# Masked cross-attention followed by a top-two mixture of eight experts

A Trainium2 kernel in raw Bass, and a series of changes to it. Each change is traced through the code, then its result is given.

The kernel attends from 4 batches of 128 tokens over 2048 keys: the last four key tiles always go through the grouped path, and the other twelve are streamed only when a flag word is above zero. Attention sums are turned back to token rows in the PSUM banks `BANK`, projected, centred, blended across the batches and stored in `xf`. Each token is then routed to two of eight experts through 160 slots per expert, four of them grid-based networks and four plain two-layer networks, and `ffn` is written once for a first round and again for overflow rounds. SP and Pool move slot rows and results through DRAM tables, PE does the matrix products and the transposes, and the vector and scalar engines evacuate PSUM and apply elementwise work. The large `arena` and the PSUM banks are reused under many names, and every order between engines comes from explicit counting semaphores.

## The inputs

The reference program's inputs, by name, type and shape:

~~~text
x: float32 [4, 128, 128]
ctx_1024: float32 [4, 2048, 128]
mask_BxSxS2_bk0: bool [4, 128, 2048]
L0_xattn_Wq: float32 [128, 128]
L0_xattn_bq: float32 [128]
L0_xattn_Wk: float32 [128, 128]
L0_xattn_bk: float32 [128]
L0_xattn_Wv: float32 [128, 128]
L0_xattn_bv: float32 [128]
L0_xattn_Wo: float32 [128, 128]
L0_xattn_bo: float32 [128]
L0_ffn_gate_W: float32 [128, 8]
L0_ffn_mlp_W1: float32 [4, 128, 512]
L0_ffn_mlp_b1: float32 [4, 512]
L0_ffn_mlp_W2: float32 [4, 512, 128]
L0_ffn_mlp_b2: float32 [4, 128]
L0_ffn_kan_ln_g0: float32 [4, 128]
L0_ffn_kan_ln_b0: float32 [4, 128]
L0_ffn_kan_sl_W0: float32 [4, 1024, 256]
L0_ffn_kan_sl_b0: float32 [4, 256]
L0_ffn_kan_ln_g1: float32 [4, 256]
L0_ffn_kan_ln_b1: float32 [4, 256]
L0_ffn_kan_sl_W1: float32 [4, 2048, 128]
L0_ffn_kan_sl_b1: float32 [4, 128]
~~~

## The kernel

This version passes the check below. Parts that the changes do not touch are left out, as marked.

~~~python
from contextlib import ExitStack
import concourse.bass as bass
from concourse import mybir
import numpy as np
F32 = mybir.dt.float32
I32 = mybir.dt.int32
U32 = mybir.dt.uint32
U8 = mybir.dt.uint8
BF16 = mybir.dt.bfloat16
ALU = mybir.AluOpType
ACT = mybir.ActivationFunctionType
AX = mybir.AxisListType.X
P = 128
B = 4
H = 8
HD = 16
VW = 32
KEYS = 2048
TILES = KEYS // P
TAIL = 4
HEAD = TILES - TAIL
CREDIT = 1
SBUFS = 3
EPS = 1e-5
NEG = 1e30
EX = 8
E2 = 4
G = 8
GRID = np.linspace(-1.2, 0.2, G).astype(np.float32)
F = 512
F2 = 256
SLOTS = 160
ROUNDS = 4
ROWS = SLOTS * ROUNDS
REST = SLOTS - P
SENT = 6
BQ, BK, G0, B0, SB0, G1, B1, SB1, MB2, MB1, BV, NV = 0, 1, 2, 6, 10, 18, 26, 34, 38, 42, 58, 59
C_ID, C_PM, C_FIRST, C_U, C_IOTA, C_EOFF, C_LT, NC = 0, 128, 136, 136, 264, 264 + SLOTS, 272 + SLOTS, 336 + SLOTS
def layer(nc, x, ctxT, mask, Wqkv, Wo, bo, gateW, KW0, KW1, MW1, MW2, vecs, consts, slots0, pairs0, tokens, out):
    slot_table = nc.dram_tensor("slot_table", [ROWS * EX, 4], U32, kind="Internal").ap()
    y_table = nc.dram_tensor("y_table", [2 * B * P + EX * SLOTS, P], F32, kind="Internal").ap()
    with ExitStack() as ctx:
        def sb(name, shape, dt=F32):
            return ctx.enter_context(nc.sbuf_tensor(name, shape, dt))
        def sem(name):
            return ctx.enter_context(nc.semaphore(name))
        cst = sb("cst", [P, NC])
# ... lines 48 to 139 left out
        ARENA = 31440
        arena = sb("arena", [P, ARENA])
        at = [0]
        def part(size, pattern=None, **kw):
            a = arena[:, at[0]:at[0] + size]
            at[0] += size
            return a.rearrange(pattern, **kw) if pattern else a
        S = part(SBUFS * H * TAIL * P, "p (u h k) -> p u h k", u=SBUFS, h=H)
        PT = part(4 * 4 * P, "p (u n) -> p u n", u=4)
        V = part(B * TAIL * H * VW, "p (b t h w) -> p b t h w", b=B, t=TAIL, h=H)
        QM = part(2 * B * P, "p (r b q) -> p r b q", r=2, b=B)
# ... lines 151 to 165 left out
        mask_i32 = mask_f.bitcast(I32).rearrange("p (b t w) -> p b t w", b=B, w=P // 4)
        h_mask_u8 = h_mask.bitcast(U8)
        oT = mask_f[:, 0:B * 256].rearrange("p (b n) -> p b n", b=B)
        on = S[:, 1, 0]
        onT = S[:, 1, 1]
        cxT = S[:, 1, 4]
        h_out = prod[:].rearrange("p (b u) d -> p b (u d)", b=B)
        spare = S[:, 1, 5:8].rearrange("p h (n d) -> p (h n) d", d=P)
        at[0] = 0
        T1 = part(2 * G * 2 * SLOTS, "p (u g c s) -> p u g c s", u=2, g=G, c=2)
        SQ1 = part(2 * G * 2 * (SLOTS + 1), "p (u g c s) -> p u g c s", u=2, g=G, c=2)
        hT = T1[:, 1].rearrange("p g c s -> p (g c s)").rearrange("p (m c s) -> p m c s", m=E2, c=4)
        T0 = T1[:, :, :, 0]
# ... lines 179 to 205 left out
        AA = ctx.enter_context(nc.psum_tensor("A", [P, 2048], F32))
        A = [AA[:, 0:1024], AA[:, 1024:2048]]
        BANK = [AA[:, j * 512:(j + 1) * 512] for j in range(4)]
        C = [ctx.enter_context(nc.psum_tensor(f"C{i}", [P, 512], F32)) for i in range(2)]
        D = [ctx.enter_context(nc.psum_tensor(f"D{i}", [P, 512], F32)) for i in range(2)]
        OV = D
        KV = [C, C, D, C]
        X = [C[0], C[1]]
        Z = [A[0][:, 0:512], A[0][:, 512:1024]]
        HID = [[a[:, 0:512], a[:, 512:1024]] for a in A]
        MEAN = A[1][:, 0:512]
        VAR = A[1][0:E2, 512:512 + SLOTS]
        Y = [d[:, 0:SLOTS + 1] for d in D]
        YN = X
# ... lines 220 to 308 left out
        pl = sem("pl")
        term_made = sem("term_made")
        rear_made = sem("rear_made")
        xf_rear = sem("xf_rear")
        xf_made = sem("xf_made")
        x2_made = sem("x2_made")
        lg_ready = sem("lg_ready")
        lg_exp = sem("lg_exp")
        upper16_made = sem("upper16_made")
        lower16_made = sem("lower16_made")
        sel_made = sem("sel_made")
        pos_made = sem("pos_made")
        totals_made = sem("totals_made")
# ... lines 322 to 367 left out
        FAR = float(1 << 20)
        def last_round_stored(eng, r):
            eng.wait_ge(round_stored, r)
        def tanh_bias(g):
            return float(-0.5 * GRID[g])
        block = ctx.enter_context(nc.Block())
        def tile_no(b, t):
            return b * TAIL + t
        GROUPED = 2 * B
        STREAMED = HEAD * B
        def load_word(eng):
            eng.wait_ge(word_made, 1)
            return eng.value_load(word_i[0:1, 0:1])
        def rows_kept(r, n):
            return (yn_kept_mlp if n < E2 else yn_kept_kan), r * E2 + n % E2 + 1
        @block.sync
        def _(sp):
# ... lines 385 to 403 left out
            with sp.If(word > 0):
                for b in range(B):
                    with sp.Fori(0, HEAD) as i:
                        sp.wait_ge(h_kv, CREDIT + i + HEAD * b)
                        sp.wait_ge(h_biased, CREDIT + i + HEAD * b)
                        sp.dma_start(h_ctx, ctxT[b, :, bass.ds(i * P, P)]).then_inc(h_in, 16)
                        sp.dma_start(h_mask_u8, mask[:, b, bass.ds(i * P, P)]).then_inc(h_in, 16)
                sp.wait_ge(h_in, 32 * STREAMED)
            sp.wait_ge(o_tok, B)
            sp.dma_start(kw1, KW1).then_inc(kw1_in, 16)
            def slots_of(row):
                for j, n in ((0, P), (1, REST)):
                    sp.dma_start(slot[0:n, j].rearrange("p e w -> p (e w)"),
                                 slot_table[bass.ds(row + j * P * EX, n * EX), :].rearrange("(p e) w -> p (e w)", e=EX)).then_inc(slots_in, 16)
            sp.wait_ge(slots_put, 32 * B)
            slots_of(0)
            sp.wait_ge(over_made, 1)
# ... lines 421 to 435 left out
        def _(pool):
# ... lines 437 to 449 left out
            for k, (lo, hi) in enumerate(((0, 1), (1, B))):
                pool.wait_ge(var_ready, hi)
                nc.gpsimd.tensor_scalar(vare[:, lo:hi], mv[:, lo:hi, 1], EPS, None, ALU.add).then_inc(eps_added, 1)
                pool.wait_ge(eps_added, k + 1)
                nc.gpsimd.tensor_tensor(rstd[:, lo:hi], vare[:, lo:hi], mhalf[:, lo:hi], ALU.pow).then_inc(rstd_made, 1)
# ... lines 455 to 457 left out
            for b in range(B):
                nc.gpsimd.tensor_scalar(mbias[:, b], mask_u8[:, b, HEAD * P:], NEG, -NEG, ALU.mult, ALU.add).then_inc(bias_made, 1)
            pool.wait_ge(wo_in, 32)
            for b in range(B):
                nc.gpsimd.tensor_tensor(xb[:, b], xs[:, b], bo_row[:], ALU.add).then_inc(xb_made, 1)
# ... lines 463 to 480 left out
            pool.wait_ge(dest_made, 1)
            for k in range(2):
                for i in range(B):
                    pool.indirect_dma_start(out=slot_table, out_offset=bass.IndirectOffsetOnAxis(ap=dest[:, k, i:i + 1], axis=0),
                                            in_=pair[:, k, i], in_offset=None).then_inc(slots_put, 16)
            pool.wait_ge(slots_in, 32)
            for e in range(SENT, EX):
                for j, n in ((0, P), (1, REST)):
                    nc.gpsimd.tensor_scalar(own_slot[0:n, e - SENT, j], token_row[0:n, :], token_of[0:n, j, e:e + 1], None, ALU.is_equal
                                            ).then_inc(own_slot_made, 1)
            def scatter_rows(n, stored):
                for j, m in ((0, P), (1, REST)):
                    pool.indirect_dma_start(out=y_table, out_offset=bass.IndirectOffsetOnAxis(ap=slot[0:m, j, n, 0:1], axis=0),
                                            in_=yn[0:m, n, j], in_offset=None).then_inc(stored, 16)
            pool.wait_ge(rows_cleared, 16)
            for n in range(SENT):
# ... lines 497 to 513 left out
        def _(act):
            act.dma_start(wqkv[:], Wqkv).then_inc(wqkv_in, 16)
            act.dma_start(cst[:, 0:C_FIRST], consts[:, 0:C_FIRST]).then_inc(ident_in, 16)
            act.dma_start(vec[:], vecs).then_inc(vec_in, 16)
            act.dma_start(wo[:], Wo).then_inc(wo_in, 16)
            act.dma_start(bo_row[:], bo.partition_broadcast(P)).then_inc(wo_in, 16)
            act.wait_ge(vec_in, 16)
            act.activation(warm[:], vec[:, 0:1], ACT.Exp)
# ... lines 522 to 529 left out
            def keep_keys_values(b):
                keep_keys(b)
                keep_values(b)
# ... lines 533 to 543 left out
            keep_keys_values(1)
            def shift(n, heads=(0, 1)):
                b, u = divmod(n, 2)
                act.wait_ge(heads_max, n + 1)
                for h in (4 * u + j for j in heads):
                    act.activation(S[:, b % SBUFS, h], S[:, b % SBUFS, h], ACT.Identity, bias=nmxb[:, b, h:h + 1], scale=1.0
                                   ).then_inc(shifted_act, 1)
# ... lines 551 to 565 left out
            with act.If(word > 0):
                with act.Fori(0, STREAMED) as i:
# ... lines 568 to 572 left out
                    act.wait_ge(h_shifted, i * 2 + 2)
                    act.activation(h_fall[:, 0, 0], h_fall[:, 0, 0], ACT.Exp).then_inc(h_probs, 1)
                    act.activation(h_S, h_S, ACT.Exp).then_inc(h_probs, 1)
                    for g in range(2):
                        act.wait_ge(h_T, i * 2 + g + 1)
                        act.activation(h_PT[:, g * 512:(g + 1) * 512], C[g][:, :], ACT.Copy).then_inc(h_Tkept, 1)
                act.wait_ge(h_both, 3)
                act.activation(h_fall[:], h_fall[:], ACT.Exp).then_inc(h_fallen, 1)
            def keep_onT(lo, hi):
# ... lines 582 to 639 left out
                def rows_out(n):
                    act.wait_ge(yn_made, r * EX + n + 1)
                    act.wait_ge(slots_in, r * 32 + 32)
                    act.activation(yn[:, n, 0], YN[n % 2][:, 0:P], ACT.Copy, scale=weight[:, 0, n:n + 1])
                    act.activation(yn[0:REST, n, 1], YN[n % 2][0:REST, P:2 * P], ACT.Copy, scale=weight[0:REST, 1, n:n + 1]
                                   ).then_inc(yn_kept_kan, 1)
# ... lines 646 to 670 left out
        def _(pe):
            mm = nc.tensor.matmul
            pe.sem_inc(h_kv, CREDIT)
            def keys(b):
                pe.wait_ge(ctx_in[b], 16)
                mm(KV[b][0][:, :], wk[:], ctx_t[:, b], start=True, stop=True).then_inc(kv_made, 1)
# ... lines 677 to 680 left out
            def features(b):
                pe.wait_ge(xn_made, b + 1)
                nc.tensor.transpose(D[0][:, b * P:(b + 1) * P] if b else BANK[0][:, 0:P], xn[:, b], ident).then_inc(xnT_made, 1)
# ... lines 684 to 706 left out
            def open_sums(b):
                mm(OV[b % 2][:, 0:256], zeros16[:, 0:P], zeros16[:, 0:256], start=True, stop=True, skip_group_check=True
                   ).then_inc(ov_zeroed, 1)
# ... lines 710 to 810 left out
            def to_features(b):
                pe.wait_ge(on_made, b + 1)
                nc.tensor.transpose(BANK[b][:, 256:256 + P], on[:, b * P:(b + 1) * P], ident).then_inc(onT_made, 1)
            def project(b):
                pe.wait_ge(onT_kept, max(1, b))
                mm(BANK[b][:, 0:P + 1], onT[:, b * P:(b + 1) * P], woc[:], start=True, stop=True).then_inc(proj_made, 1)
            def tile(m):
                transposes(m)
                mix(m - 2)
            pe.wait_ge(scores_kept, GROUPED)
            pe.wait_ge(woc_made, 1)
            to_queries(0)
            to_queries(1)
# ... lines 824 to 852 left out
            pe.wait_ge(cx_made, B)
            nc.tensor.transpose(C[1][:, 0:P], cx[:, B - 1, 0:P], ident).then_inc(cxT_made, 1)
            pe.wait_ge(cxT_kept, 2)
            mm(D[0][:, (B - 1) * EX:B * EX], cxT[:, (B - 1) * P:], gate[:], start=True, stop=True).then_inc(gates_made, 1)
# ... lines 857 to 866 left out
            for t in range(B):
                pe.wait_ge(term_made, 2 * t + 2)
                last = mm(BANK[2][:, 0:2 * P], ident, prod[:, 2 * t:2 * t + 2].rearrange("p s d -> p (s d)"), start=(t == 0), stop=(t == B - 1))
            last.then_inc(rear_made, 1)
            pe.wait_ge(row_w_made, 1)
            pe.wait_ge(spread_w_made, 1)
            def ffn(r, again):
                if again:
                    last_round_stored(pe, r)
                def gather(n):
                    if n >= 2:
                        pe.wait_ge(xe_kept, r * EX + n - 1)
                    for i in range(B):
                        pe.wait_ge(onehot_made, (r * EX + n) * B + i + 1)
                        if n == 0 and i < 2 and not again:
                            pe.wait_ge(xf_made, 2 * B - 1 + i)
                        if n == 0 and i == 2 and not again:
                            pe.wait_ge(xf_rear, 1)
                        last = mm(X[n % 2][:, 0:SLOTS], xf[:, i], onehot[:, n % 4, i], start=(i == 0), stop=(i == B - 1))
                    last.then_inc(gathered, 1)
                def layer0(n):
                    if n >= 2:
                        pe.wait_ge(z_kept, r * E2 + n - 1)
                    for c in range(2):
                        if c == 1 and n >= 2:
                            variances(n - 2)
                        for g in range(G):
                            if c == 0 and g % 4 == 0:
                                pe.wait_ge(sq0_made, r * 8 + 2 * n + g // 4 + 1)
                            last = mm(Z[n % 2][:, c * (SLOTS + 1):(c + 1) * (SLOTS + 1)], kw0[:, n, g, c * P:(c + 1) * P],
                                      SQ0[:, n % 2, g], start=(g == 0), stop=(g == G - 1))
                    last.then_inc(z_made, 1)
                def means(n):
                    pe.wait_ge(z_kept, r * E2 + n + 1)
                    if n:
                        pe.wait_ge(zd_made, r * E2 + n)
                    for c in range(2):
                        last = mm(MEAN[:, 0:SLOTS], mean_w[:], zs[:, n, c], start=(c == 0), stop=(c == 1))
                    last.then_inc(mean_made, 1)
                def variances(n):
                    pe.wait_ge(zq_made, r * E2 + n + 1)
                    for c in range(2):
                        last = mm(VAR, row_w[:, n], zq[:, n, c], start=(n == 0 and c == 0), stop=(n == E2 - 1 and c == 1))
                    if n == E2 - 1:
                        last.then_inc(vars_made, 1)
                def spread(n):
                    if n == 0:
                        pe.wait_ge(inverse_made, r + 1)
                        pe.wait_ge(xe_kept, r * EX + EX)
                    if n >= 2:
                        pe.wait_ge(scaled, r * E2 + n - 1)
                    mm(X[n % 2][:, 0:SLOTS], spread_w[:, n], rsd, start=True, stop=True).then_inc(spread_made, 1)
                def up(m):
                    pe.wait_ge(xe_kept, r * EX + E2 + m + 1)
                    if m == 1:
                        pe.wait_ge(vars_kept, r + 1)
                    for c in range(4):
                        if m >= 2 and c % 2 == 0:
                            pe.wait_ge(hid_kept, r * 16 + 4 * (m - 2) + c + 2)
                        last = mm(HID[m % 2][c // 2][:, c % 2 * SLOTS:(c % 2 + 1) * SLOTS], mw1[:, m, c * P:(c + 1) * P], xe[:, E2 + m],
                                  start=True, stop=True)
                        if c % 2:
                            last.then_inc(hid_made, 1)
                def down(m):
                    if m >= 2:
                        pe.wait_ge(yT_kept, r * EX + m - 1)
                    for c in range(4):
                        pe.wait_ge(hid_kept, r * 16 + 4 * m + c + 1)
                        last = mm(Y[m % 2][:, 0:SLOTS], mw2[:, m, c], hT[:, m, c], start=(c == 0), stop=(c == 3))
                    last.then_inc(y_made, 1)
# ... lines 937 to 947 left out
                def to_rows(n):
# ... lines 949 to 951 left out
                    else:
                        pe.wait_ge(scaled, r * E2 + E2)
                    nc.tensor.transpose(YN[n % 2][:, 0:P], yT[:, n % 2, 0:P], ident)
                    nc.tensor.transpose(YN[n % 2][0:REST, P:2 * P], yT[:, n % 2, P:SLOTS], ident).then_inc(yn_made, 1)
                gather(0)
                gather(1)
                for n in range(E2):
                    layer0(n)
                    if n:
                        means(n - 1)
                    gather(n + 2)
                means(3)
                variances(2)
                gather(6)
                variances(3)
                pe.wait_ge(z_kept, r * E2 + E2)
                up(0)
                gather(7)
                up(1)
                spread(0)
                spread(1)
                down(0)
                spread(2)
                spread(3)
                up(2)
                down(1)
                up(3)
                to_rows(0)
                down(2)
                to_rows(1)
                down(3)
# ... lines 983 to 1015 left out
        def _(dve):
# ... lines 1017 to 1020 left out
            def own(ins):
                count[0] += 1
                ins.then_inc(dv, 1)
            def own_done():
                dve.wait_ge(dv, count[0])
# ... lines 1026 to 1036 left out
            def normed(blocks):
                dve.wait_ge(rstd_made, 2 if blocks[0] else 1)
                for b in blocks:
                    v.tensor_scalar(xn[:, b], xs[:, b], mv[:, b, 0:1], rstd[:, b:b + 1], ALU.subtract, ALU.mult).then_inc(xn_made, 1)
            def keep_xnT(n, lo, hi):
                dve.wait_ge(xnT_made, hi)
                v.tensor_copy(xnT[:, lo * P:hi * P], (D[0] if lo else BANK[0])[:, lo * P:hi * P]).then_inc(xnT_kept, 1)
            dve.wait_ge(var_ready, 1)
            normed((0,))
            dve.wait_ge(vec_in, 16)
            dve.wait_ge(ident_in, 16)
            v.tensor_scalar(bq2[:], parity, vec[:, BQ:BQ + 1], None, ALU.mult).then_inc(bq_made, 1)
            keep_xnT(0, 0, 1)
            dve.wait_ge(var_ready, B)
            normed((1, 2, 3))
            keep_xnT(1, 1, B)
            def keep_scores(b, u):
                n = 2 * b + u
                dve.wait_ge(scores_made, n + 1)
                if u == 0:
                    dve.wait_ge(bias_made, b + 1)
                if b >= SBUFS:
                    dve.wait_ge(probsT_made, TAIL * (n - 2 * SBUFS + 1))
                    dve.wait_ge(shifted_dve, 2 * (n - 2 * SBUFS + 1))
                    dve.wait_ge(shifted_act, 2 * (n - 2 * SBUFS + 1))
                for j in range(4):
                    h = 4 * u + j
                    last = v.tensor_tensor_reduce(S[:, b % SBUFS, h], BANK[j], mbias[:, b], 1.0, -NEG, ALU.add, ALU.max, mx0[:, b, h:h + 1])
                last.then_inc(scores_kept, 1)
            def shift(b, u):
                n = 2 * b + u
                dve.wait_ge(scores_kept, n + 1)
                four = slice(4 * u, 4 * u + 4)
                v.tensor_scalar(nmxb[:, b, four], mx0[:, b, four], -1.0, None, ALU.mult).then_inc(heads_max, 1)
                dve.wait_ge(heads_max, n + 1)
                for h in (4 * u + 2, 4 * u + 3):
                    v.tensor_scalar(S[:, b % SBUFS, h], S[:, b % SBUFS, h], nmxb[:, b, h:h + 1], None, ALU.add).then_inc(shifted_dve, 1)
            def keep_sums(b):
                dve.wait_ge(mixed, 2 * TAIL * (b + 1))
                dve.wait_ge(ov_zeroed, b + 1)
                v.tensor_copy(oT[:, b], OV[b % 2][:, 0:256]).then_inc(oT_kept, 1)
# ... lines 1078 to 1088 left out
            own_done()
            v.tensor_scalar(flags[:], flags[:], 0.0, None, ALU.is_gt).then_inc(flags_made, 1)
            dve.wait_ge(flags_made, 1)
            own(v.tensor_tensor(notwipe[:], flags[:, 0], flags[:, 1], ALU.max))
# ... lines 1093 to 1105 left out
            keep_sums(1)
            dve.wait_ge(wo_in, 32)
            own(v.tensor_reduce(wsum_o[:], wo[:], AX, ALU.add))
            own_done()
            own(v.tensor_scalar(woc[:, P:], wsum_o[:], 1.0 / P, None, ALU.mult))
            own_done()
            v.tensor_scalar(woc[:, 0:P], wo[:], woc[:, P:], None, ALU.subtract).then_inc(woc_made, 1)
            keep_scores(3, 1)
            shift(3, 1)
            word = load_word(dve)
            def wide(ap, n):
                return ap.unsqueeze(2).broadcast_to([P, H, n])
            otok = AA[:, :].rearrange("p (b n) -> p b n", b=B)[:, :, 0:256].rearrange("p b (h w) -> p b h w", w=VW)
            def join_head(b):
                dve.wait_ge(o_tok, b + 1)
                v.tensor_tensor(otok[:, b], otok[:, b], wide(h_fall[:, 0, b], VW), ALU.mult).then_inc(h_joined, 1)
                dve.wait_ge(h_joined, 2 * b + 3)
                v.tensor_tensor(otok[:, b], otok[:, b], h_out[:, b].rearrange("p (h w) -> p h w", w=VW), ALU.add).then_inc(h_joined, 1)
                dve.wait_ge(h_joined, 2 * b + 4)
            with dve.If(word > 0):
                v.memset(h_out, 0.0).then_inc(h_queries, 1)
                for b in range(B):
                    done = HEAD * b
# ... lines 1129 to 1131 left out
                    with dve.Fori(0, HEAD) as i:
# ... lines 1133 to 1139 left out
                        dve.wait_ge(h_kept, i + done + 1)
                        v.tensor_reduce(mxt[:], h_S, AX, ALU.max).then_inc(h_max, 1)
                        dve.wait_ge(h_max, i + done + 1)
                        v.scalar_tensor_tensor(nmxt[:], mxt[:], -1.0, nmxh[:, b], ALU.mult, ALU.min).then_inc(h_bound, 1)
                        dve.wait_ge(h_bound, i * 2 + 2 * done + 1)
                        v.tensor_tensor(h_fall[:, 0, 0], nmxt[:], nmxh[:, b], ALU.subtract).then_inc(h_shifted, 1)
                        v.tensor_tensor(h_S, h_S, wide(nmxt[:], P), ALU.add).then_inc(h_shifted, 1)
                        dve.wait_ge(h_shifted, i * 2 + 2 * done + 1)
                        v.tensor_copy(nmxh[:, b], nmxt[:]).then_inc(h_bound, 1)
                        dve.wait_ge(h_mixed, i + done + 1)
                        v.tensor_copy(h_oT, OV[1][:, 0:256]).then_inc(h_oT_kept, 1)
                        dve.wait_ge(h_probs, i * 2 + 2 * done + 1)
                        v.tensor_tensor(mine, mine, wide(h_fall[:, 0, 0], VW), ALU.mult).then_inc(h_scaled, 1)
                        dve.wait_ge(h_scaled, i + done + 1)
                        dve.wait_ge(h_tok, i + done + 1)
                        v.tensor_tensor(mine, mine, C[0][:, 0:256].rearrange("p (h w) -> p h w", w=VW), ALU.add).then_inc(h_added, 1)
                        dve.wait_ge(h_added, CREDIT + i + done + 1)
                        dve.wait_ge(h_bound, i * 2 + 2 * done + 2)
                v.tensor_scalar(h_nm[:], mx0[:], -1.0, None, ALU.mult).then_inc(h_both, 1)
                dve.wait_ge(h_both, 1)
                v.tensor_tensor(h_nm[:], h_nm[:], nmxh[:], ALU.min).then_inc(h_joined, 1)
                dve.wait_ge(h_joined, 1)
                v.tensor_tensor(h_fall[:, 0], mx0[:], h_nm[:], ALU.add).then_inc(h_both, 1)
                v.tensor_tensor(h_fall[:, 1], h_nm[:], nmxh[:], ALU.subtract).then_inc(h_both, 1)
                dve.wait_ge(h_fallen, 1)
                outs = h_out.rearrange("p b (h w) -> p (b h) w", w=VW)
                v.tensor_tensor(outs, outs, h_fall[:, 1].rearrange("p b h -> p (b h)").unsqueeze(2).broadcast_to([P, B * H, VW]), ALU.mult
                                ).then_inc(h_joined, 1)
                dve.wait_ge(h_joined, 2)
            def divided(b):
                dve.wait_ge(o_tok, b + 1)
                with dve.If(word > 0):
                    join_head(b)
                own(v.reciprocal(rden[:, b], otok[:, b, :, HD]))
                own_done()
                v.tensor_tensor(on[:, b * P:(b + 1) * P].rearrange("p (h w) -> p h w", w=HD), otok[:, b, :, 0:HD],
                                rden[:, b].unsqueeze(2).broadcast_to([P, H, HD]), ALU.mult).then_inc(on_made, 1)
            def centred(b):
                dve.wait_ge(proj_made, b + 1)
                v.scalar_tensor_tensor(cx[:, b], BANK[b][:, 0:P + 1], notwipe[:, b:b + 1], xba[:, b], ALU.mult, ALU.add).then_inc(cx_made, 1)
            def products(*pairs):
                for s, t in pairs:
                    dve.wait_ge(cx_made, t + 1)
                    own(v.tensor_tensor_reduce(spare[:, s + t * (t + 1) // 2], cx[:, s, 0:P], cx[:, t, 0:P], 1.0, 0.0, ALU.mult, ALU.add, gram[:, s, t:t + 1]))
            dve.wait_ge(shifted_act, 8)
            divided(0)
            divided(1)
            dve.wait_ge(xb_made, B)
            own(v.tensor_reduce(xb_sum[:], xb[:], AX, ALU.add))
            own_done()
# ... lines 1190 to 1195 left out
            v.tensor_copy(lower16[:], cst[:, C_LT:C_LT + EX * EX]).then_inc(lower16_made, 1)
            v.tensor_copy(spread_w[:], ident[0:E2, 0:E2].unsqueeze(2).broadcast_to([E2, E2, P])).then_inc(spread_w_made, 1)
            own(v.tensor_scalar(hvec[:, 0:8], vec[:, G0:G0 + 8], 0.5, None, ALU.mult))
            own(v.tensor_scalar(hvec[:, 8:24], vec[:, G1:G1 + 16], 0.5, None, ALU.mult))
            own_done()
            centred(0)
            centred(1)
            products((0, 0), (0, 1), (1, 1))
            divided(2)
            centred(2)
            keep_sums(3)
            divided(3)
            products((0, 2), (1, 2), (2, 2))
            own_done()
            own(v.tensor_copy(gram[:, 1:3, 0], gram[:, 0, 1:3]))
            own(v.tensor_copy(gram[:, 2, 1:2], gram[:, 1, 2:3]))
            centred(3)
            products((3, 3))
            own_done()
            v.tensor_scalar(var1[:], gram[:].rearrange("p s t -> p (s t)")[:, 0::B + 1], 1.0 / P, EPS, ALU.mult, ALU.add).then_inc(var1_made, 1)
            products((0, 3), (1, 3), (2, 3))
            own_done()
            own(v.tensor_copy(gram[:, 3, 0:3], gram[:, 0:3, 3]))
            own_done()
            def by_row(ap):
                return ap.unsqueeze(2).broadcast_to([P, B, B])
            def by_column(ap):
                return ap.unsqueeze(1).broadcast_to([P, B, B])
            dve.wait_ge(rstd1_made, 1)
            own(v.tensor_tensor(gr[:], gram[:], by_column(rstd1[:]), ALU.mult))
            own_done()
            own(v.tensor_tensor(sc[:], gr[:], by_row(rstd1[:]), ALU.mult))
            own_done()
            own(v.tensor_reduce(scm[:], sc[:], AX, ALU.max))
            own_done()
            v.tensor_tensor(scd[:], sc[:], by_row(scm[:]), ALU.subtract).then_inc(sc_ready, 1)
            dve.wait_ge(sc_exp, 1)
            own(v.tensor_reduce(scs[:], sce[:], AX, ALU.add))
            own(v.tensor_tensor(ser[:], sce[:], by_column(rstd1[:]), ALU.mult))
            dve.wait_ge(dv, count[0] - 1)
            own(v.reciprocal(scr[:], scs[:]))
            own_done()
            own(v.tensor_tensor(ser[:], ser[:], by_row(scr[:]), ALU.mult))
# ... lines 1239 to 1246 left out
            own(v.tensor_reduce(lgr[:], gateq[:], AX, ALU.add))
            own_done()
            mine = lgr[:].unsqueeze(3).broadcast_to([P, B, EX, EX])
            other = lgr[:].unsqueeze(2).broadcast_to([P, B, EX, EX])
            dve.wait_ge(lower16_made, 1)
            own(v.tensor_tensor(cmp_eq[:], other, mine, ALU.is_equal))
            v.memset(SQ1[:, :, :, :, SLOTS:], 1.0).then_inc(sq_ones, 1)
            dve.wait_ge(quad_made, 1)
            own(v.tensor_reduce(var2[:, 0], quad[:, 1].rearrange("p s t u -> p s (t u)"), AX, ALU.add))
            own_done()
            v.tensor_scalar(var2[:, 1], var2[:, 0], 1.0 / P, EPS, ALU.mult, ALU.add).then_inc(var2_made, 1)
            own(v.tensor_tensor(cmp_gt[:], other, mine, ALU.is_gt))
            own(v.tensor_tensor(cmp_eq[:], cmp_eq[:], lower16[:].rearrange("p (a b) -> p a b", a=EX).unsqueeze(1).broadcast_to([P, B, EX, EX]), ALU.mult))
            own_done()
            own(v.tensor_tensor(cmp_gt[:], cmp_gt[:], cmp_eq[:], ALU.add))
            own_done()
            own(v.tensor_reduce(rank[:], cmp_gt[:], AX, ALU.add))
            own_done()
            v.tensor_scalar(sel[:], rank[:], 1.5, None, ALU.is_lt).then_inc(sel_made, 1)
            def blended(t):
                for s in range(2):
                    if t == 0:
                        ins = v.tensor_scalar(xf[:, s], cx[:, 0, 0:P], coef[:, s, 0:1], None, ALU.mult)
                    else:
                        dve.wait_ge(xf_made, 2 * t + s - 1)
                        ins = v.scalar_tensor_tensor(xf[:, s], cx[:, t, 0:P], coef[:, s, t:t + 1], xf[:, s], ALU.mult, ALU.add)
                    ins.then_inc(xf_made, 1)
            dve.wait_ge(coef_made, 1)
            blended(0)
# ... lines 1276 to 1282 left out
            own(v.scalar_tensor_tensor(rowid[:], pos, float(EX), eoff.unsqueeze(1).broadcast_to([P, B, EX]), ALU.mult, ALU.add))
            dve.wait_ge(sq_ones, 1)
            dve.wait_ge(rstd3_made, 1)
            def gate_logits():
# ... lines 1287 to 1290 left out
                own_done()
                v.tensor_tensor(lgd[:], lgs[:], lgm[:].unsqueeze(2).broadcast_to([P, B, EX]), ALU.subtract).then_inc(lg_ready, 1)
            def route_weights():
                dve.wait_ge(totals_made, 1)
                own(v.tensor_reduce(cmax[:], D[0][0:1, 64:64 + EX], AX, ALU.max))
                own_done()
                v.tensor_scalar(over_i[:], cmax[:], float(SLOTS), None, ALU.is_gt).then_inc(over_made, 1)
                own(v.scalar_tensor_tensor(dtmp[:, 0], sel[:], -FAR, rowid[:], ALU.mult, ALU.add))
                own(v.tensor_tensor(dtmp[:, 1], rowid[:], sel[:], ALU.mult))
# ... lines 1300 to 1320 left out
            def ffn(r, again, off):
                mine = [0]
                def step(ins):
                    mine[0] += 1
                    ins.then_inc(fv, 1)
                def step_done(back=0):
                    dve.wait_ge(fv, off + (mine[0] - back))
                if again:
                    last_round_stored(dve, r)
                    step(v.tensor_scalar(posm[:], posm[:], -float(SLOTS), None, ALU.add))
                    step_done()
                def choose(n):
                    e = E2 + n if n < E2 else n - E2
                    if n >= 4:
                        dve.wait_ge(gathered, r * EX + n - 3)
                    for i in range(B):
                        if n < E2:
                            ins = v.tensor_scalar(onehot[:, n % 4, i], iota1, posm[:, i, e:e + 1], rstd3[:, i:i + 1], ALU.is_equal, ALU.mult)
                        else:
                            ins = v.tensor_scalar(onehot[:, n % 4, i], iota1, posm[:, i, e:e + 1], None, ALU.is_equal)
                        ins.then_inc(onehot_made, 1)
                def keep_tokens(n):
                    dve.wait_ge(gathered, r * EX + n + 1)
                    if n < E2:
                        ins = v.tensor_scalar(xe[:, n], X[n % 2][:, 0:SLOTS], hvec[:, n:n + 1], hvec[:, 4 + n:5 + n],
                                              ALU.mult, ALU.add)
                    else:
                        ins = v.tensor_copy(xe[:, n], X[n % 2][:, 0:SLOTS])
                    ins.then_inc(xe_kept, 1)
                def squares0(n, gs=(0, 4)):
                    for g in gs:
                        dve.wait_ge(t0_made, r * 8 + 2 * n + g // 4 + 1)
                        if n >= 2 and g == 0:
                            dve.wait_ge(z_made, r * E2 + n - 1)
                        t = T0[:, n % 2, g:g + 4]
                        v.tensor_tensor(SQ0[:, n % 2, g:g + 4, 0:SLOTS], t, t, ALU.mult).then_inc(sq0_made, 1)
# ... lines 1357 to 1363 left out
                def centre(n):
                    dve.wait_ge(mean_made, r * E2 + n + 1)
                    v.tensor_tensor(zd[:, n], zs[:, n], MEAN[:, 0:SLOTS].unsqueeze(1).broadcast_to([P, 2, SLOTS]), ALU.subtract
                                    ).then_inc(zd_made, 1)
                    dve.wait_ge(zd_made, r * E2 + n + 1)
                    v.tensor_tensor(zq[:, n], zd[:, n], zd[:, n], ALU.mult).then_inc(zq_made, 1)
                def keep_vars():
                    dve.wait_ge(vars_made, r + 1)
                    v.tensor_scalar(var, VAR, EPS, None, ALU.add).then_inc(vars_kept, 1)
                def invert():
                    dve.wait_ge(std_made, r + 1)
                    v.reciprocal(rsd, var).then_inc(inverse_made, 1)
                def scale(n):
                    dve.wait_ge(spread_made, r * E2 + n + 1)
                    v.tensor_tensor(zq[:, n], zd[:, n], X[n % 2][:, 0:SLOTS].unsqueeze(1).broadcast_to([P, 2, SLOTS]), ALU.mult
                                    ).then_inc(scaled, 1)
                def affine(n):
                    dve.wait_ge(scaled, r * E2 + n + 1)
                    for c in range(2):
                        k = 2 * n + c
                        ins = v.tensor_scalar(zs[:, n, c], zq[:, n, c], hvec[:, 8 + k:9 + k], hvec[:, 16 + k:17 + k], ALU.mult, ALU.add)
                        if c == 0:
                            step(ins)
                        else:
                            step_done()
                            ins.then_inc(u1_made, 1)
                def squares1(n, gs=range(G)):
                    for g in gs[::2]:
                        dve.wait_ge(t1_made, r * 16 + 4 * n + g // 2 + 1)
                        if g == 0 and n >= 2:
                            dve.wait_ge(y_made, r * EX + E2 + n - 1)
                        if g == 0 and n == 0:
                            dve.wait_ge(z_made, r * E2 + E2)
                        for c in range(2):
                            t = T1[:, n % 2, g:g + 2, c]
                            ins = v.tensor_tensor(SQ1[:, n % 2, g:g + 2, c, 0:SLOTS], t, t, ALU.mult)
                        ins.then_inc(sq1_made, 1)
                def keep_y(n):
                    dve.wait_ge(y_made, r * EX + n + 1)
                    if n >= 2:
                        dve.wait_ge(yn_made, r * EX + n - 1)
                    y = Y[n % 2]
                    if n < E2:
                        v.tensor_scalar(yT[:, n % 2], y[:, 0:SLOTS], vec[:, MB2 + n:MB2 + n + 1], None, ALU.add).then_inc(yT_kept, 1)
                    else:
                        k = n - E2
                        step(v.tensor_tensor(cy[:, k:k + 1], y[:, SLOTS:SLOTS + 1], vec[:, SB1 + k:SB1 + k + 1], ALU.add))
                        step_done()
                        v.tensor_scalar(yT[:, n % 2], y[:, 0:SLOTS], -1.0, cy[:, k:k + 1], ALU.mult, ALU.add).then_inc(yT_kept, 1)
                def rows_out(n):
                    dve.wait_ge(yn_made, r * EX + n + 1)
                    dve.wait_ge(slots_in, r * 32 + 32)
                    v.tensor_scalar(yn[:, n, 0], YN[n % 2][:, 0:P], weight[:, 0, n:n + 1], None, ALU.mult)
                    v.tensor_scalar(yn[0:REST, n, 1], YN[n % 2][0:REST, P:2 * P], weight[0:REST, 1, n:n + 1], None, ALU.mult
                                    ).then_inc(yn_kept_mlp, 1)
# ... lines 1419 to 1431 left out
                for n in range(E2):
                    keep_z(n)
                    if n:
                        centre(n - 1)
                    keep_tokens(n + 2)
                    if n + 2 < E2:
                        squares0(n + 2)
                    if n < 3:
                        choose(n + 4)
                    if n == 2:
                        choose(7)
                centre(3)
                keep_tokens(6)
                keep_vars()
                invert()
                keep_tokens(7)
                scale(0)
                scale(1)
                affine(0)
                scale(2)
                scale(3)
                affine(1)
                keep_y(0)
                keep_y(1)
                rows_out(0)
                affine(2)
                keep_y(2)
                rows_out(1)
                squares1(0, range(0, 2))
                keep_y(3)
                rows_out(2)
                squares1(0, range(2, 8))
                affine(3)
                squares1(1)
                rows_out(3)
                keep_y(4)
                squares1(2)
                keep_y(5)
                squares1(3)
                keep_y(6)
                keep_y(7)
                return mine[0]
            own_done()
            steps = ffn(0, False, 0)
            over = dve.value_load(over_i[0:1, 0:1])
            x2_flat = x2[:].rearrange("p b d -> p (b d)")
            x2_halves = x2[:].rearrange("p (u b) d -> p u (b d)", u=2)
# ... lines 1479 to 1507 left out
    c[:, C_LT:C_LT + EX * EX] = (e[None, :] < e[:, None]).reshape(-1)
    return c
def slot_rows(row, token):
    r = np.zeros((len(row), 4), np.uint32)
    r[:, 0] = row
    r[:, 2] = np.asarray(token, np.float32).view(np.uint32)
    return r
def arrays_of(i):
    def a(name):
        return np.asarray(i[name])
    order = np.arange(P).reshape(2, 4, HD).transpose(1, 0, 2).reshape(P)
    rows = [a("L0_xattn_bq")[order].reshape(1, P), a("L0_xattn_bk")[order].reshape(1, P), a("L0_ffn_kan_ln_g0"), a("L0_ffn_kan_ln_b0"),
            a("L0_ffn_kan_sl_b0").reshape(-1, P), a("L0_ffn_kan_ln_g1").reshape(-1, P), a("L0_ffn_kan_ln_b1").reshape(-1, P),
            a("L0_ffn_kan_sl_b1"), a("L0_ffn_mlp_b2"), a("L0_ffn_mlp_b1").reshape(-1, P),
            a("L0_xattn_bv").reshape(1, P)]
    return {
        "x": a("x").transpose(1, 0, 2),
        "ctxT": a("ctx_1024").transpose(0, 2, 1),
        "mask": a("mask_BxSxS2_bk0").transpose(1, 0, 2),
        "Wqkv": np.stack([a("L0_xattn_Wq")[:, order], a("L0_xattn_Wk")[:, order], a("L0_xattn_Wv")], 1),
        "Wo": a("L0_xattn_Wo"),
        "bo": a("L0_xattn_bo"),
        "gateW": a("L0_ffn_gate_W"),
        "KW0": a("L0_ffn_kan_sl_W0").reshape(E2, P, G, F2).transpose(1, 0, 2, 3),
        "KW1": a("L0_ffn_kan_sl_W1").reshape(E2, 2, P, G, P).transpose(2, 0, 1, 3, 4),
        "MW1": a("L0_ffn_mlp_W1").transpose(1, 0, 2),
        "MW2": a("L0_ffn_mlp_W2").reshape(E2, 4, P, P).transpose(2, 0, 1, 3),
        "vecs": np.concatenate(rows, 0).T,
        "consts": constants(),
        "slots0": slot_rows(2 * B * P + np.arange(ROWS * EX) % (EX * SLOTS), np.full(ROWS * EX, -1.0)),
        "pairs0": slot_rows(np.arange(2 * B * P).reshape(2, P, B).transpose(0, 2, 1).reshape(-1), np.arange(2 * B * P) % (B * P)).reshape(2, B, P, 4).transpose(2, 0, 1, 3),
        "tokens": np.arange(B * P, dtype=np.float32).reshape(1, B * P),
    }
def build(nc, arrays):
    args = []
    for name, value in arrays.items():
        args.append(nc.dram_tensor(name, value.shape, mybir.dt.from_np(value.dtype), kind="ExternalInput").ap())
    out = nc.dram_tensor("out", (B, P, P), F32, kind="ExternalOutput").ap()
# ... lines 1546 to 1556 left out
~~~

## The check

Each version is built for the chip and then run in the instruction-level simulator with its race detector on. The run must end, and the outputs must be finite and agree with the reference within bounds. A version can fail by a data race (a PSUM bank conflict among them), a semaphore race, a deadlock, NaN or inf, wrong values, a read of memory that it has not written, or a refusal by the build. The simulator fills memory that was never written with NaN and refuses most reads of bytes that still belong to an earlier tile.

## Change 1, to the kernel above

~~~diff
--- before.py
+++ after.py
@@ -34,10 +34,12 @@
 ROWS = SLOTS * ROUNDS
 REST = SLOTS - P
 SENT = 6
+FETCH = 6
 BQ, BK, G0, B0, SB0, G1, B1, SB1, MB2, MB1, BV, NV = 0, 1, 2, 6, 10, 18, 26, 34, 38, 42, 58, 59
 C_ID, C_PM, C_FIRST, C_U, C_IOTA, C_EOFF, C_LT, NC = 0, 128, 136, 136, 264, 264 + SLOTS, 272 + SLOTS, 336 + SLOTS
 def layer(nc, x, ctxT, mask, Wqkv, Wo, bo, gateW, KW0, KW1, MW1, MW2, vecs, consts, slots0, pairs0, tokens, out):
     slot_table = nc.dram_tensor("slot_table", [ROWS * EX, 4], U32, kind="Internal").ap()
+    x_table = nc.dram_tensor("x_table", [B * P, P], F32, kind="Internal").ap()
     y_table = nc.dram_tensor("y_table", [2 * B * P + EX * SLOTS, P], F32, kind="Internal").ap()
     with ExitStack() as ctx:
         def sb(name, shape, dt=F32):
@@ -169,6 +171,7 @@
         on = S[:, 1, 0]
         onT = S[:, 1, 1]
         cxT = S[:, 1, 4]
+        fetched = prod[:, 0:2 * (EX - FETCH)].rearrange("p (e j) d -> p e j d", j=2)
         h_out = prod[:].rearrange("p (b u) d -> p b (u d)", b=B)
         spare = S[:, 1, 5:8].rearrange("p h (n d) -> p (h n) d", d=P)
         at[0] = 0
@@ -312,6 +315,8 @@
         xf_rear = sem("xf_rear")
         xf_made = sem("xf_made")
         x2_made = sem("x2_made")
+        xf_stored = sem("xf_stored")
+        fetched_in = sem("fetched_in")
         lg_ready = sem("lg_ready")
         lg_exp = sem("lg_exp")
         upper16_made = sem("upper16_made")
@@ -411,6 +416,9 @@
                 sp.wait_ge(h_in, 32 * STREAMED)
             sp.wait_ge(o_tok, B)
             sp.dma_start(kw1, KW1).then_inc(kw1_in, 16)
+            sp.wait_ge(xf_made, 8)
+            sp.wait_ge(xf_rear, 1)
+            sp.dma_start(x_table.rearrange("(b p) d -> p b d", p=P), xf[:]).then_inc(xf_stored, 16)
             def slots_of(row):
                 for j, n in ((0, P), (1, REST)):
                     sp.dma_start(slot[0:n, j].rearrange("p e w -> p (e w)"),
@@ -484,6 +492,12 @@
                     pool.indirect_dma_start(out=slot_table, out_offset=bass.IndirectOffsetOnAxis(ap=dest[:, k, i:i + 1], axis=0),
                                             in_=pair[:, k, i], in_offset=None).then_inc(slots_put, 16)
             pool.wait_ge(slots_in, 32)
+            pool.wait_ge(xf_stored, 16)
+            pool.wait_ge(rear_made, 1)
+            for n in range(FETCH, EX):
+                for j, m in ((0, P), (1, REST)):
+                    pool.indirect_dma_start(out=fetched[0:m, n - FETCH, j], out_offset=None, in_=x_table,
+                                            in_offset=bass.IndirectOffsetOnAxis(ap=slot[0:m, j, n - E2, 3:4], axis=0)).then_inc(fetched_in, 16)
             for e in range(SENT, EX):
                 for j, n in ((0, P), (1, REST)):
                     nc.gpsimd.tensor_scalar(own_slot[0:n, e - SENT, j], token_row[0:n, :], token_of[0:n, j, e:e + 1], None, ALU.is_equal
@@ -877,13 +891,18 @@
                     if n >= 2:
                         pe.wait_ge(xe_kept, r * EX + n - 1)
                     for i in range(B):
-                        pe.wait_ge(onehot_made, (r * EX + n) * B + i + 1)
+                        pe.wait_ge(onehot_made, (r * EX + n) * B + i + 1 - (B * (EX - FETCH) if again else 0))
                         if n == 0 and i < 2 and not again:
                             pe.wait_ge(xf_made, 2 * B - 1 + i)
                         if n == 0 and i == 2 and not again:
                             pe.wait_ge(xf_rear, 1)
                         last = mm(X[n % 2][:, 0:SLOTS], xf[:, i], onehot[:, n % 4, i], start=(i == 0), stop=(i == B - 1))
                     last.then_inc(gathered, 1)
+                def fetch(n):
+                    pe.wait_ge(scaled, n - E2 + 1)
+                    pe.wait_ge(fetched_in, 32 * (n - FETCH + 1))
+                    nc.tensor.transpose(X[n % 2][:, 0:P], fetched[:, n - FETCH, 0], ident)
+                    nc.tensor.transpose(X[n % 2][:, P:SLOTS], fetched[0:REST, n - FETCH, 1], ident[0:REST, 0:REST]).then_inc(gathered, 1)
                 def layer0(n):
                     if n >= 2:
                         pe.wait_ge(z_kept, r * E2 + n - 1)
@@ -912,7 +931,7 @@
                 def spread(n):
                     if n == 0:
                         pe.wait_ge(inverse_made, r + 1)
-                        pe.wait_ge(xe_kept, r * EX + EX)
+                        pe.wait_ge(xe_kept, r * EX + EX if again else FETCH)
                     if n >= 2:
                         pe.wait_ge(scaled, r * E2 + n - 1)
                     mm(X[n % 2][:, 0:SLOTS], spread_w[:, n], rsd, start=True, stop=True).then_inc(spread_made, 1)
@@ -962,17 +981,22 @@
                     gather(n + 2)
                 means(3)
                 variances(2)
-                gather(6)
+                if again:
+                    gather(6)
                 variances(3)
                 pe.wait_ge(z_kept, r * E2 + E2)
                 up(0)
-                gather(7)
+                if again:
+                    gather(7)
                 up(1)
                 spread(0)
                 spread(1)
                 down(0)
                 spread(2)
                 spread(3)
+                if not again:
+                    fetch(6)
+                    fetch(7)
                 up(2)
                 down(1)
                 up(3)
@@ -1436,20 +1460,25 @@
                     keep_tokens(n + 2)
                     if n + 2 < E2:
                         squares0(n + 2)
-                    if n < 3:
+                    if n < (3 if again else 2):
                         choose(n + 4)
-                    if n == 2:
+                    if n == 2 and again:
                         choose(7)
                 centre(3)
-                keep_tokens(6)
+                if again:
+                    keep_tokens(6)
                 keep_vars()
                 invert()
-                keep_tokens(7)
+                if again:
+                    keep_tokens(7)
                 scale(0)
                 scale(1)
                 affine(0)
                 scale(2)
                 scale(3)
+                if not again:
+                    keep_tokens(6)
+                    keep_tokens(7)
                 affine(1)
                 keep_y(0)
                 keep_y(1)
@@ -1511,6 +1540,7 @@
     r = np.zeros((len(row), 4), np.uint32)
     r[:, 0] = row
     r[:, 2] = np.asarray(token, np.float32).view(np.uint32)
+    r[:, 3] = np.maximum(token, 0)
     return r
 def arrays_of(i):
     def a(name):
~~~

In the first round the tokens of experts 2 and 3 (`gather(6)` and `gather(7)`) are fetched by indirect DMA from a new `x_table` and transposed, replacing their one-hot gathers. Two things are to be checked: whether `fetched_in` reaching 32 shows that both of expert 2's DMAs have landed while expert 3's are in flight, and whether `prod` is free when `fetched` is written.

The Pool loop `for n in range(FETCH, EX)` issues four indirect DMAs into `fetched`, two for expert 2 and then two for expert 3. Each ends in `.then_inc(fetched_in, 16)`, and no wait stands between them. `fetch(6)` waits on `32 * (n - FETCH + 1)`, which is 32; `fetch(7)` waits for 64, the full total.

The Trainium skill, page "DMA: Bandwidth & Descriptors", states that the 16 increments come one from each engine as its share lands, and that early increments of a later DMA on the same semaphore can fill an earlier one's count. Sixteen from the first DMA, ten from the second and six from the third make 32, with six engines' shares of `fetched[0:REST, 0, 1]` still missing.

`fetched` is `prod[:, 0:4]`. Four matmuls read all eight blocks of `prod`, the last increments `rear_made`, and Pool waits for that before the loop, so the buffer is free. The wait for 32, however, identifies no fixed pair of DMAs, and expert 2's transposes may read rows that have not arrived.

Verdict: it fails with a semaphore race.

Result: the version failed with a semaphore race.

~~~text
SemaphoreRace: PE (I-1775) waits for semaphore $199 fetched_in >= 32, which can be met by Pool (I-288) (incremented it to 16), Pool (I-291) (incremented it to 32) and also by Pool (I-294) (incremented it to 48), Pool (I-297) (incremented it to 64): on hardware the wait may pass after either.
~~~

## Change 2, to the kernel above

~~~diff
--- before.py
+++ after.py
@@ -34,10 +34,12 @@
 ROWS = SLOTS * ROUNDS
 REST = SLOTS - P
 SENT = 6
+FETCH = 6
 BQ, BK, G0, B0, SB0, G1, B1, SB1, MB2, MB1, BV, NV = 0, 1, 2, 6, 10, 18, 26, 34, 38, 42, 58, 59
 C_ID, C_PM, C_FIRST, C_U, C_IOTA, C_EOFF, C_LT, NC = 0, 128, 136, 136, 264, 264 + SLOTS, 272 + SLOTS, 336 + SLOTS
 def layer(nc, x, ctxT, mask, Wqkv, Wo, bo, gateW, KW0, KW1, MW1, MW2, vecs, consts, slots0, pairs0, tokens, out):
     slot_table = nc.dram_tensor("slot_table", [ROWS * EX, 4], U32, kind="Internal").ap()
+    x_table = nc.dram_tensor("x_table", [B * P, P], F32, kind="Internal").ap()
     y_table = nc.dram_tensor("y_table", [2 * B * P + EX * SLOTS, P], F32, kind="Internal").ap()
     with ExitStack() as ctx:
         def sb(name, shape, dt=F32):
@@ -169,6 +171,7 @@
         on = S[:, 1, 0]
         onT = S[:, 1, 1]
         cxT = S[:, 1, 4]
+        fetched = prod[:, 0:2 * (EX - FETCH)].rearrange("p (e j) d -> p e j d", j=2)
         h_out = prod[:].rearrange("p (b u) d -> p b (u d)", b=B)
         spare = S[:, 1, 5:8].rearrange("p h (n d) -> p (h n) d", d=P)
         at[0] = 0
@@ -312,6 +315,8 @@
         xf_rear = sem("xf_rear")
         xf_made = sem("xf_made")
         x2_made = sem("x2_made")
+        xf_stored = sem("xf_stored")
+        fetched_in = [sem(f"fetched_in{k}") for k in range(EX - FETCH)]
         lg_ready = sem("lg_ready")
         lg_exp = sem("lg_exp")
         upper16_made = sem("upper16_made")
@@ -411,6 +416,9 @@
                 sp.wait_ge(h_in, 32 * STREAMED)
             sp.wait_ge(o_tok, B)
             sp.dma_start(kw1, KW1).then_inc(kw1_in, 16)
+            sp.wait_ge(xf_made, 8)
+            sp.wait_ge(xf_rear, 1)
+            sp.dma_start(x_table.rearrange("(b p) d -> p b d", p=P), xf[:]).then_inc(xf_stored, 16)
             def slots_of(row):
                 for j, n in ((0, P), (1, REST)):
                     sp.dma_start(slot[0:n, j].rearrange("p e w -> p (e w)"),
@@ -484,6 +492,12 @@
                     pool.indirect_dma_start(out=slot_table, out_offset=bass.IndirectOffsetOnAxis(ap=dest[:, k, i:i + 1], axis=0),
                                             in_=pair[:, k, i], in_offset=None).then_inc(slots_put, 16)
             pool.wait_ge(slots_in, 32)
+            pool.wait_ge(xf_stored, 16)
+            pool.wait_ge(rear_made, 1)
+            for n in range(FETCH, EX):
+                for j, m in ((0, P), (1, REST)):
+                    pool.indirect_dma_start(out=fetched[0:m, n - FETCH, j], out_offset=None, in_=x_table,
+                                            in_offset=bass.IndirectOffsetOnAxis(ap=slot[0:m, j, n - E2, 3:4], axis=0)).then_inc(fetched_in[n - FETCH], 16)
             for e in range(SENT, EX):
                 for j, n in ((0, P), (1, REST)):
                     nc.gpsimd.tensor_scalar(own_slot[0:n, e - SENT, j], token_row[0:n, :], token_of[0:n, j, e:e + 1], None, ALU.is_equal
@@ -877,13 +891,18 @@
                     if n >= 2:
                         pe.wait_ge(xe_kept, r * EX + n - 1)
                     for i in range(B):
-                        pe.wait_ge(onehot_made, (r * EX + n) * B + i + 1)
+                        pe.wait_ge(onehot_made, (r * EX + n) * B + i + 1 - (B * (EX - FETCH) if again else 0))
                         if n == 0 and i < 2 and not again:
                             pe.wait_ge(xf_made, 2 * B - 1 + i)
                         if n == 0 and i == 2 and not again:
                             pe.wait_ge(xf_rear, 1)
                         last = mm(X[n % 2][:, 0:SLOTS], xf[:, i], onehot[:, n % 4, i], start=(i == 0), stop=(i == B - 1))
                     last.then_inc(gathered, 1)
+                def fetch(n):
+                    pe.wait_ge(scaled, n - E2 + 1)
+                    pe.wait_ge(fetched_in[n - FETCH], 32)
+                    nc.tensor.transpose(X[n % 2][:, 0:P], fetched[:, n - FETCH, 0], ident)
+                    nc.tensor.transpose(X[n % 2][:, P:SLOTS], fetched[0:REST, n - FETCH, 1], ident[0:REST, 0:REST]).then_inc(gathered, 1)
                 def layer0(n):
                     if n >= 2:
                         pe.wait_ge(z_kept, r * E2 + n - 1)
@@ -912,7 +931,7 @@
                 def spread(n):
                     if n == 0:
                         pe.wait_ge(inverse_made, r + 1)
-                        pe.wait_ge(xe_kept, r * EX + EX)
+                        pe.wait_ge(xe_kept, r * EX + EX if again else FETCH)
                     if n >= 2:
                         pe.wait_ge(scaled, r * E2 + n - 1)
                     mm(X[n % 2][:, 0:SLOTS], spread_w[:, n], rsd, start=True, stop=True).then_inc(spread_made, 1)
@@ -962,17 +981,22 @@
                     gather(n + 2)
                 means(3)
                 variances(2)
-                gather(6)
+                if again:
+                    gather(6)
                 variances(3)
                 pe.wait_ge(z_kept, r * E2 + E2)
                 up(0)
-                gather(7)
+                if again:
+                    gather(7)
                 up(1)
                 spread(0)
                 spread(1)
                 down(0)
                 spread(2)
                 spread(3)
+                if not again:
+                    fetch(6)
+                    fetch(7)
                 up(2)
                 down(1)
                 up(3)
@@ -1436,20 +1460,25 @@
                     keep_tokens(n + 2)
                     if n + 2 < E2:
                         squares0(n + 2)
-                    if n < 3:
+                    if n < (3 if again else 2):
                         choose(n + 4)
-                    if n == 2:
+                    if n == 2 and again:
                         choose(7)
                 centre(3)
-                keep_tokens(6)
+                if again:
+                    keep_tokens(6)
                 keep_vars()
                 invert()
-                keep_tokens(7)
+                if again:
+                    keep_tokens(7)
                 scale(0)
                 scale(1)
                 affine(0)
                 scale(2)
                 scale(3)
+                if not again:
+                    keep_tokens(6)
+                    keep_tokens(7)
                 affine(1)
                 keep_y(0)
                 keep_y(1)
@@ -1511,6 +1540,7 @@
     r = np.zeros((len(row), 4), np.uint32)
     r[:, 0] = row
     r[:, 2] = np.asarray(token, np.float32).view(np.uint32)
+    r[:, 3] = np.maximum(token, 0)
     return r
 def arrays_of(i):
     def a(name):
~~~

In the first round the tokens of experts 2 and 3 (`gather(6)` and `gather(7)`) come by indirect DMA from a new `x_table`, with one `fetched_in` semaphore per expert, and are transposed into `X`. Two things are to be checked: whether all accesses to `prod` are ordered before the DMAs that write `fetched`, and whether the waits on `onehot_made`, `gathered` and `xe_kept` match the new counts and order.

`fetched` is `prod[:, 0:4]`. The four matmuls that read `prod[:, 2 * t:2 * t + 2]` wait for `term_made` up to 8, and the last one increments `rear_made`. The Trainium skill, page "TensorE: Matmul & The Clock Gate", says matmuls complete in program order, so `pool.wait_ge(rear_made, 1)` covers all four reads. `join_head` reads `prod` as `h_out`; the vector engine waits `h_joined` at `2 * b + 4` before going on to `blended`, whose `xf_made` at 8 precedes `xf_stored`, also awaited by Pool.

In the first round `choose` runs for six experts, 24 increments, and the last `gather(5)` wait is 24. A later round starts at `32 * r - 8`, which is 24 plus 32 per completed repeat. `spread(0)` waits for `xe_kept` at 6, the calls made by then. `fetch(6)` and `fetch(7)` follow `spread(3)`, wait for `scaled` at 3 and 4, and raise `gathered` to 7 and 8 for the moved `keep_tokens`. `up(2)` and `up(3)` wait for `xe_kept` at 7 and 8, so `X` is read out before `to_rows(0)` reuses it.

Verdict: it passes the check.

Result: the version passed the check.

## Change 3, to the kernel above

~~~diff
--- before.py
+++ after.py
@@ -1155,14 +1155,14 @@
                         v.tensor_tensor(mine, mine, C[0][:, 0:256].rearrange("p (h w) -> p h w", w=VW), ALU.add).then_inc(h_added, 1)
                         dve.wait_ge(h_added, CREDIT + i + done + 1)
                         dve.wait_ge(h_bound, i * 2 + 2 * done + 2)
-                v.tensor_scalar(h_nm[:], mx0[:], -1.0, None, ALU.mult).then_inc(h_both, 1)
+                v.tensor_scalar(nmxb[:], mx0[:], -1.0, None, ALU.mult).then_inc(h_both, 1)
                 dve.wait_ge(h_both, 1)
-                v.tensor_tensor(h_nm[:], h_nm[:], nmxh[:], ALU.min).then_inc(h_joined, 1)
+                v.tensor_tensor(nmxb[:], nmxb[:], nmxh[:], ALU.min).then_inc(h_joined, 1)
                 dve.wait_ge(h_joined, 1)
-                v.tensor_tensor(h_fall[:, 0], mx0[:], h_nm[:], ALU.add).then_inc(h_both, 1)
-                v.tensor_tensor(h_fall[:, 1], h_nm[:], nmxh[:], ALU.subtract).then_inc(h_both, 1)
+                v.tensor_tensor(h_fall[:, 0], mx0[:], nmxb[:], ALU.add).then_inc(h_both, 1)
+                v.tensor_tensor(h_fall[:, 1], nmxb[:], nmxh[:], ALU.subtract).then_inc(h_both, 1)
                 dve.wait_ge(h_fallen, 1)
-                outs = h_out.rearrange("p b (h w) -> p (b h) w", w=VW)
+                outs = h_out[:].rearrange("p b (h w) -> p (b h) w", w=VW)
                 v.tensor_tensor(outs, outs, h_fall[:, 1].rearrange("p b h -> p (b h)").unsqueeze(2).broadcast_to([P, B * H, VW]), ALU.mult
                                 ).then_inc(h_joined, 1)
                 dve.wait_ge(h_joined, 2)
@@ -1180,7 +1180,18 @@
             def products(*pairs):
                 for s, t in pairs:
                     dve.wait_ge(cx_made, t + 1)
-                    own(v.tensor_tensor_reduce(spare[:, s + t * (t + 1) // 2], cx[:, s, 0:P], cx[:, t, 0:P], 1.0, 0.0, ALU.mult, ALU.add, gram[:, s, t:t + 1]))
+                    own(v.tensor_tensor_reduce(prod[:, t], cx[:, s, 0:P], cx[:, t, 0:P], 1.0, 0.0, ALU.mult, ALU.add, gram[:, s, t:t + 1]))
+            keep_scores(3, 0)
+            shift(3, 0)
+            keep_sums(1)
+            dve.wait_ge(wo_in, 32)
+            own(v.tensor_reduce(wsum_o[:], wo[:], AX, ALU.add))
+            own_done()
+            own(v.tensor_scalar(woc[:, P:], wsum_o[:], 1.0 / P, None, ALU.mult))
+            own_done()
+            v.tensor_scalar(woc[:, 0:P], wo[:], woc[:, P:], None, ALU.subtract).then_inc(woc_made, 1)
+            keep_scores(3, 1)
+            shift(3, 1)
             dve.wait_ge(shifted_act, 8)
             divided(0)
             divided(1)
@@ -1204,11 +1215,11 @@
             divided(2)
             centred(2)
             keep_sums(3)
-            divided(3)
             products((0, 2), (1, 2), (2, 2))
             own_done()
             own(v.tensor_copy(gram[:, 1:3, 0], gram[:, 0, 1:3]))
             own(v.tensor_copy(gram[:, 2, 1:2], gram[:, 1, 2:3]))
+            divided(3)
             centred(3)
             products((3, 3))
             own_done()
@@ -1229,6 +1240,7 @@
             own(v.tensor_reduce(scm[:], sc[:], AX, ALU.max))
             own_done()
             v.tensor_tensor(scd[:], sc[:], by_row(scm[:]), ALU.subtract).then_inc(sc_ready, 1)
+            v.memset(SQ1[:, :, :, :, SLOTS:], 1.0).then_inc(sq_ones, 1)
             dve.wait_ge(sc_exp, 1)
             own(v.tensor_reduce(scs[:], sce[:], AX, ALU.add))
             own(v.tensor_tensor(ser[:], sce[:], by_column(rstd1[:]), ALU.mult))
@@ -1250,7 +1262,7 @@
             other = lgr[:].unsqueeze(2).broadcast_to([P, B, EX, EX])
             dve.wait_ge(lower16_made, 1)
             own(v.tensor_tensor(cmp_eq[:], other, mine, ALU.is_equal))
-            v.memset(SQ1[:, :, :, :, SLOTS:], 1.0).then_inc(sq_ones, 1)
+            own(v.tensor_tensor(cmp_gt[:], other, mine, ALU.is_gt))
             dve.wait_ge(quad_made, 1)
             own(v.tensor_reduce(var2[:, 0], quad[:, 1].rearrange("p s t u -> p s (t u)"), AX, ALU.add))
             own_done()
~~~

The join uses `nmxb` instead of `h_nm`, `products` writes to `prod`, the `keep_scores(3, ...)` to `shift(3, 1)` sequence is issued again, `divided(3)` and the `SQ1` memset are placed differently, and a second `cmp_gt` comparison is added. Two things are to be checked: whether `BANK` holds batch 3's scores at the second `keep_scores` calls, and whether the memset's `SQ1` columns are free at its earlier position.

`keep_scores` increments `scores_kept` once per call, and PE waits `pe.wait_ge(scores_kept, GROUPED)`, 8, and `woc_made` at 1 before `to_queries(0)`. The existing `keep_scores(3, 1)` is the eighth call, so PE may then go on. The outcome of `to_queries(0)` is what `divided(0)` reads after `o_tok`, as `otok[:, 0]`: columns 0 to 255 of `BANK[0]`.

The repeated `keep_scores(3, 0)` reads all of `BANK[0]` before any wait on `o_tok`. Its own waits, such as `scores_made` at 7 and `shifted_act` at 2, were met by the first call. PE's writes and this read are unordered in one bank on all quadrants, which the Trainium skill, page "PSUM — Partial Sum Buffer", calls a collision, and the scores are no longer kept there.

`SQ1` starts at column 5120 of `arena`; its ones column for index 8 is 5120 + 8 · 161 + 160 = 6568. That lies in batch 3's part of `cxT`, 6528 to 6655, and between `centred(3)` and the moved memset there is no wait on `gates_made`. This second fault comes later in the vector engine's order, so the bank conflict is met first.

Verdict: it fails with a data race.

Result: the version failed with a data race.

~~~text
PsumBankConflict: PSUM bank conflict (core 0): DVE READ(A) and the earlier PE WRITE(A) both use PSUM bank 0, partitions 0-31, and nothing orders them: the earlier instruction is PE instruction #258 and engine DVE is only synchronized with PE instructions through #224. Two engines may not access one 2048-byte PSUM bank within the same 32-partition quadrant at the same time, reads included and whether or not their bytes overlap (here partitions 0-127 on PE and 0-127 on DVE): the bank is one single-ported RAM per partition and the hardware does not arbitrate. On trn2 the NEFF runs to completion and NRT reports TRAINIUM_NC_ERROR_TYPE_PSUM_COLLISION (NRT_EXEC_COMPLETED_WITH_ERR, code 1004), a colliding read can return corrupted data and a colliding Activation or DVE write is mostly dropped; measured for every pairing of a PE write, an Activation read or write and a DVE read or write in one block, clean across quadrants and across banks. Order the two with a semaphore wait, or put them on different banks. (neuron-cc's scheduler fences such pairs, in a pass concourse does not run; Tile serializes the accesses to each PSUM bank.)
[cut]
~~~
